# A change to a kernel

A Trainium2 kernel in raw Bass. Each change is traced through the code before it is run; then its result is given, and at the end why.

## The inputs

From the reference program:

~~~python
kernel_name = 'mk_lm_tower_d1_tok_ids768_r4_295233'
~~~

The reference program's inputs, by name, type and shape:

~~~text
x: int32 [32, 256]
mask_BS_i1_0: int32 [32, 256]
L0_tok_emb_word: float32 [8000, 192]
L0_tok_emb_pos: float32 [1024, 192]
L0_tok_emb_ln_s: float32 [192]
L0_tok_emb_ln_b: float32 [192]
L0_tok_Wq: float32 [4, 192, 192]
L0_tok_bq: float32 [4, 192]
L0_tok_Wk: float32 [4, 192, 192]
L0_tok_bk: float32 [4, 192]
L0_tok_Wv: float32 [4, 192, 192]
L0_tok_bv: float32 [4, 192]
L0_tok_Wo: float32 [4, 192, 192]
L0_tok_bo: float32 [4, 192]
L0_tok_ln1_s: float32 [4, 192]
L0_tok_ln1_b: float32 [4, 192]
L0_tok_W1: float32 [4, 192, 768]
L0_tok_b1: float32 [4, 768]
L0_tok_W2: float32 [4, 768, 192]
L0_tok_b2: float32 [4, 192]
L0_tok_ln2_s: float32 [4, 192]
L0_tok_ln2_b: float32 [4, 192]
L0_attn_W_attn: float32 [192, 576]
L0_attn_b_attn: float32 [576]
L0_attn_W_proj: float32 [192, 192]
L0_attn_b_proj: float32 [192]
L0_ffn_gate_weight: float32 [16, 192]
L0_ffn_Wg: float32 [16, 768, 192]
L0_ffn_Wu: float32 [16, 768, 192]
L0_ffn_Wd: float32 [16, 192, 768]
L0_ffn_Ws_g: float32 [384, 192]
L0_ffn_Ws_u: float32 [384, 192]
L0_ffn_Ws_d: float32 [192, 384]
~~~

## The kernel

This version passes the check below. Parts that the changes do not touch are left out, as marked.

~~~python
import numpy as np
import concourse.bass as bass
from concourse import mybir
from collections import namedtuple
from contextlib import ExitStack
F32 = mybir.dt.float32
BF16 = mybir.dt.bfloat16
I32 = mybir.dt.int32
ALU = mybir.AluOpType
ACT = mybir.ActivationFunctionType
AX = mybir.AxisListType.X
P = 128
D = 192
DC = 96
NH = 12
DH = 16
S = 256
W = 64
T = S // P
FF = 768
FC = FF // P
FS = 384
FSC = FS // P
E = 16
NST = 2
# ... lines 26 to 28 left out
SIG0 = D + D64
XROW = SIG0 + E
# ... lines 31 to 34 left out
ST = (0, 1)
BAND_COLS = [(0, 0, 192), (192, 64, 192)]
CAUSAL_Q = [(0, 0, 128), (128, 0, 256)]
CAUSAL_K = [(0, 0, 256), (256, 128, 128)]
SCOLS = 384
TOK_STACK_LINKS = 1
CAUSAL_STACK_LINKS = 7
# ... lines 42 to 48 stand in the diff
def constants():
    def cols(ranges, fn):
        m = np.zeros((P, SCOLS), np.float32)
        for t, (c, f0, w) in enumerate(ranges):
# ... lines 53 to 57 left out
    masks = np.stack([
# ... lines 59 to 78 left out
    before = same & (r[:, None] < r[None, :])
# ... lines 80 to 89 left out
def wait_apart(eng, sem, value, held, held_value):
    eng.lower_val(value)
    eng.wait_ge(held, held_value)
    eng.wait_ge(sem, value)
# ... lines 94 to 107 left out
class Phase:
# ... lines 109 to 112 left out
    def value(self, key, it, k=None):
        n = self.n[key]
        return it * n + ((n if k is None else k) + (key in self.lifted))
    def wait(self, eng, key, s, it, k=None):
        assert k != 0 or key in self.lifted, key
        eng.wait_ge(self.sem[key][s], self.value(key, it, k))
    def wait_apart(self, eng, key, s, it, k, held, held_value):
        wait_apart(eng, self.sem[key][s], self.value(key, it, k), held, held_value)
    def inc(self, ins, key, s):
        ins.then_inc(self.sem[key][s], 16 if key in ("h_in", "am_in", "h_st", "x_st", "y_st", "s_st", "xp", "mr", "mT") else 1)
def build(nc, a, out, B, L, V):
    ctx = ExitStack()
    with ctx:
        N = B * S
        NT = N // P
        PAIRS = B // NST
        NIT = L * PAIRS
        CAP = N // E * 2
        hbuf = nc.dram_tensor("hbuf", [(L + 1) * N + NST * S, D], F32, kind="Internal").ap()
# ... lines 132 to 134 left out
        ids_d = nc.dram_tensor("ids_d", [E, CAP], I32, kind="Internal").ap()
# ... lines 136 to 139 left out
def embed(nc, a, hbuf, am_d, B, V, HROWS):
    N = B * S
    NT = N // P
    G = 4
# ... lines 144 to 146 left out
    with ExitStack() as ctx:
# ... lines 148 to 172 left out
        def _(sp):
# ... lines 174 to 179 left out
            sp.dma_start(am_d[B:B + NST, :], mw[0][0:NST, 0:S]).then_inc(am_st, 16)
            for g in range(STEPS):
                sp.wait_ge(z_ok, g + 1)
                rows = hbuf[g * G * P:(g + 1) * G * P, :]
                sp.dma_start(rows.rearrange("(t p) d -> p t d", p=P), z[g % 2][:]).then_inc(z_out[g % 2], 16)
                if g == 0:
                    rows = hbuf[HROWS:HROWS + G * P, :]
                    sp.dma_start(rows.rearrange("(t p) d -> p t d", p=P), z[0][:]).then_inc(z_out[0], 16)
# ... lines 188 to 207 left out
        def _(dve):
            n = [0]
            def link(ins):
                n[0] += 1
                ins.then_inc(chain, 1)
                dve.wait_ge(chain, n[0])
# ... lines 214 to 222 left out
            src = 0
            for sh in (1, 2, 4, 8, 16, 32, 64):
# ... lines 225 to 228 left out
                src = 1 - src
# ... lines 230 to 233 left out
            def moments(g):
# ... lines 235 to 244 left out
                nc.vector.tensor_scalar(ve[u][:], mv[u][:, :, 1], 1e-12, None, ALU.add).then_inc(var_ok, 1)
# ... lines 246 to 263 left out
def tower(nc, a, hbuf, am_d, xs, sd, out, B, L):
    N = B * S
    NT = N // P
    PAIRS = B // NST
    NIT = L * PAIRS
    with ExitStack() as ctx:
# ... lines 270 to 272 left out
        banks = [ctx.enter_context(nc.psum_tensor(f"banks{s}", [P, 4, 512], F32)) for s in ST]
        bank = [[banks[s][:, i, :] for i in range(4)] for s in ST]
# ... lines 275 to 285 left out
        eye = sb("eye", [P, P], F32)
# ... lines 287 to 297 left out
        hT = sbs("hT", [DC, 2, S], F32)
        qk = sbs("qk", [P, T, 2, NH, DH], F32)
# ... lines 300 to 306 left out
        mx = sbs("mx", [P, T, NH], F32)
# ... lines 308 to 315 left out
        att = sbs("att", [P, T, D], F32)
        resid = sbs("resid", [P, T, D], F32)
        resid2 = sbs("resid2", [P, T, D], F32)
        h1 = sbs("h1", [P, T, D], F32)
        hout = sbs("hout", [P, T, D], F32)
# ... lines 321 to 324 left out
        gw = sb("gw", [DC, 2, E], F32)
        xr = sbs("xr", [P, T, XROW], F32)
        sig = sbs("sig", [P, T, E], F32)
        sT = sbs("sT", [E, S], F32)
        w_qk, w_v, w_back, w_ffn, w_bo = sem("w_qk"), sem("w_v"), sem("w_back"), sem("w_ffn"), sem("w_bo")
        c_in, c_ok, kb_ok, half_ok = sem("c_in"), sem("c_ok"), sem("kb_ok"), sem("half_ok")
# ... lines 331 to 336 left out
        tok = Phase(layer_sems, dict(
            common, am_in=16, wam=1, u_ps=1, hb=1, hb2=1, w1_ps=3, g=FC, w2_ps=1, r2=1, var2=1, rstd2=1, h2=1,
            h_st=16, sl=TOK_STACK_LINKS, fl=MAX_LINKS, bl=TOK_BACK_LINKS, b2=FFN_LINKS), "t",
            ("h1", "h1T", "r2", "h_st", "xp"))
        flat_tok = lambda x: x[:].rearrange("p t d -> p (t d)")
        flat_pT = lambda s: pT[s][:].rearrange("p a b -> p (a b)")
# ... lines 343 to 348 left out
        def pe_hidden_T(ph, pe, G, F, causal):
            s = G.s
            if F:
                ph.wait(pe, "mx", F.s, F.it, 5)
            ph.wait(pe, "x0" if causal else "h_in", s, G.it)
            ph.inc(pe_transposes((h1 if causal else hcur)[s], bank[s][0]), "hT_ps", s)
        def pe_qk(ph, pe, G, F):
            s = G.s
            ph.wait(pe, "hT", s, G.it)
            if F:
                ph.wait(pe, "mx", F.s, F.it)
            if G.wqk is not None:
                pe.wait_ge(w_qk, G.wqk)
            for t in range(T):
                for c in range(2):
# ... lines 364 to 375 stand in the diff
                for c in range(2):
                    last = nc.tensor.matmul(dst[:, t * D:(t + 1) * D], hTa[s][rows_of(c), c, t * P:(t + 1) * P],
                                            wv[rows_of(c), c, :], start=(c == 0), stop=(c == 1))
            ph.inc(last, "v_ps", s)
        def pe_scores1(ph, pe, F, K, h, masks, qcols, causal):
# ... lines 381 to 395 stand in the diff
            dst = bank[s][h % 4]
            nc.tensor.matmul(dst[:, 0:SCOLS], eyeb[:], maskb[:, masks, :], start=True, stop=False)
            for t, (c0, f0, w) in enumerate(qcols):
# ... lines 399 to 410 stand in the diff
                ph.wait(pe, "p", s, K.it, h - 1)
            dst = bank[s][h % 2]
            nc.tensor.matmul(dst[:, 0:SCOLS], eyeb[:], maskb[:, masks + 1, :], start=True, stop=False)
            for t, (c0, f0, w) in enumerate(kcols):
                last = nc.tensor.matmul(dst[:, c0:c0 + w], kT[s][:, h, t * P:(t + 1) * P],
                                        qT[s][:, h, f0:f0 + w], start=False, stop=(t == T - 1))
            ph.inc(last, "sc2", s)
        def pe_products(ph, pe, K, g, kcols):
# ... lines 419 to 422 left out
            dst = bank[s][2 + g // 2]
# ... lines 424 to 434 left out
        def pe_unkept(ph, pe, K):
            s = K.s
            ph.wait(pe, "wam", s, K.it)
            ph.wait(pe, "p", s, K.it, NH - 1)
# ... lines 439 to 444 left out
        def pe_output(ph, pe, K):
            s = K.s
            ph.wait(pe, "ot", s, K.it)
            for t in range(T):
                for g in range(3):
                    last = nc.tensor.transpose(bank[s][1 + t][:, g * P:(g + 1) * P],
                                               oT[s][:, g * S + t * P:g * S + (t + 1) * P], eye[:])
                ph.inc(last, "otT_ps", s)
        def pe_att_T(ph, pe, K):
            ph.wait(pe, "att", K.s, K.it)
            ph.inc(pe_transposes(att[K.s], bank[K.s][3]), "aT_ps", K.s)
        def pe_project(ph, pe, K):
            s = K.s
            ph.wait(pe, "aT", s, K.it)
            if K.wb is not None:
                pe.wait_ge(w_back, K.wb)
            for t in range(T):
                for c in range(2):
# ... lines 463 to 470 stand in the diff
        def pe_up(ph, pe, B, j):
            s = B.s
            if j == 0:
                ph.wait(pe, "h1T", s, B.it)
                pe.wait_ge(w_ffn, B.wf)
            for f in (2 * j, 2 * j + 1):
                for c in range(2):
                    last = nc.tensor.matmul(up_bank(s, j)[:, (f % 2) * S:(f % 2 + 1) * S],
                                            w1[:, c, f * P:(f + 1) * P], hT[s][:, c, :],
                                            start=(c == 0), stop=(c == 1))
            ph.inc(last, "w1_ps", s)
        def pe_down(ph, pe, K):
            s = K.s
            for t in range(T):
                for f in range(FC):
                    if t == 0 and f in (0, FC - 2, FC - 1):
                        ph.wait(pe, "g", s, K.it, max(FC - 2, f + 1))
                    last = nc.tensor.matmul(bank[1 - s][1][:, t * D:(t + 1) * D],
# ... lines 489 to 521 stand in the diff
        def pe_scores(ph, pe, V, F, K):
            causal = ph is not tok
# ... lines 524 to 530 stand in the diff
                    pe_products(ph, pe, K, PROD.index(i), kcols)
        def tensor_token(ph, pe, G, V, F, K, B):
            pe_scores(ph, pe, V, F, K)
            pe_hidden_T(ph, pe, G, F, False)
            if K:
                pe_unkept(ph, pe, K)
                pe_output(ph, pe, K)
            pe_qk(ph, pe, G, F)
# ... lines 539 to 545 stand in the diff
                for j in range(FC // 2):
                    pe_up(ph, pe, B, j)
            if K:
# ... lines 549 to 581 stand in the diff
            for t in range(T):
                ph.wait(act, "qk_ps", s, G.it, t + 1)
                ph.inc(nc.scalar.copy(stack[s][:, t].rearrange("p s h (m d) -> p (s h) m d", d=DH)[:, :, 0, :],
                                      bank[s][1 + t][:, 0:2 * D].rearrange("p (x d) -> p x d", d=DH)), "qh", s)
        def act_qk(ph, act, G):
            s = G.s
            for t in range(T):
                ph.wait(act, "qk_ps", s, G.it, t + 1)
                ph.inc(nc.scalar.copy(qk[s][:, t].rearrange("p s h d -> p (s h d)"), bank[s][1 + t][:, 0:2 * D]), "qk", s)
        def act_probabilities(ph, act, K):
            s = K.s
            for h in range(NH):
                ph.wait(act, "sc2", s, K.it, h + 1)
                if h >= NPT:
                    ph.wait(act, "pv", s, K.it, h - NPT + 1)
                ph.inc(nc.scalar.activation(pT[s][:, h % NPT, :], bank[s][h % 2][:, 0:SCOLS], ACT.Exp, scale=SCALE), "p", s)
            ph.wait(act, "pv", s, K.it, 8)
            nc.scalar.copy(oT[s][:, 0:2 * S], bank[s][2][:])
            ph.wait(act, "pv", s, K.it)
# ... lines 601 to 604 left out
        def act_att(ph, act, K):
            ph.wait(act, "aT_ps", K.s, K.it)
            ph.inc(nc.scalar.copy(hT[K.s][:], bank[K.s][3][0:DC, :]), "aT", K.s)
        def act_h1(ph, act, K):
            ph.wait(act, "h1T_ps", K.s, K.it)
            ph.inc(nc.scalar.copy(hT[K.s][:], bank[K.s][3][0:DC, :]), "h1T", K.s)
        def scalar_token(ph, act, G, V, F, K, B):
            if K:
                act_probabilities(ph, act, K)
            act_hidden(ph, act, G)
            act_top(ph, act, G)
# ... lines 616 to 622 stand in the diff
                for f in range(FC):
                    ph.wait(act, "w1_ps", s, B.it, f // 2 + 1)
                    ph.inc(nc.scalar.activation(flat_pT(s)[:, f * S:(f + 1) * S],
                                                up_bank(s, f // 2)[:, (f % 2) * S:(f % 2 + 1) * S],
# ... lines 627 to 656 stand in the diff
                self.base = turn.it * ph.n[key]
            def link(self, fn):
                if self.k:
                    self.wait()
                self.inc(fn())
            def inc(self, ins):
                self.k += 1
                ins.then_inc(self.ph.sem[self.key][self.s], 1)
            def wait(self):
                self.dve.wait_ge(self.ph.sem[self.key][self.s], self.base + self.k)
            def wait_apart(self, held, held_value):
                wait_apart(self.dve, self.ph.sem[self.key][self.s], self.base + self.k, held, held_value)
            def end(self):
                assert self.k == self.ph.n[self.key], (self.key, self.k)
# ... lines 671 to 682 left out
        def norm_scale(ch, it, x, dst, key, done=None, twice=False):
# ... lines 684 to 715 left out
        def rotary(eng, step, s, t):
            even_odd = lambda x, o: x[s][:, t].rearrange("p s h (i e) -> p (s h) i e", e=2)[:, :, :, o]
            heads = lambda x: x[s][:, t].rearrange("p s h d -> p (s h) d")
            step(lambda: eng.tensor_tensor(
                even_odd(rem, 0), even_odd(qk, 1), rope[:, t, 1, 0:8].unsqueeze(1).to_broadcast([P, 2 * NH, 8]),
                ALU.mult))
            step(lambda: eng.tensor_tensor(
                even_odd(rem, 1), even_odd(qk, 0), rope[:, t, 2, 0:8].unsqueeze(1).to_broadcast([P, 2 * NH, 8]),
                ALU.mult))
            step(lambda: eng.tensor_tensor(
                heads(qk), heads(qk), rope[:, t, 0, :].unsqueeze(1).to_broadcast([P, 2 * NH, DH]), ALU.mult))
            step(lambda: eng.tensor_tensor(heads(qk), heads(qk), heads(rem), ALU.add))
        def dve_stack(ph, dve, ch, F, kbcol, split):
            s = F.s
            flat = lambda x: x[:].rearrange("p t s h d -> p (t s h) d")
            sl = lambda i: stack[s][:].rearrange("p t s h (m d) -> p (t s h) m d", d=DH)[:, :, i, :]
            side = lambda w: stack[s][:, :, w].rearrange("p t h (m d) -> p t h m d", d=DH)
            ph.wait(dve, "qk", s, F.it)
            if split:
                ph.wait(dve, "xp", s, F.it, 0)
# ... lines 736 to 746 left out
        def dve_row_max(ph, dve, F, p, qcols):
            s = F.s
            ph.wait(dve, "sc1", s, F.it, 2 * p + 2)
            src, at = banks[s][:, 2 * (p % 2):2 * (p % 2) + 2, :], slice(2 * p, 2 * p + 2)
# ... lines 751 to 757 left out
        def dve_maxima(ph, dve, ch, F):
            s = F.s
            ph.wait(dve, "mx", s, F.it)
            ch.inc(nc.vector.tensor_scalar(mx[s][:], mx[s][:], M_FLOOR, None, ALU.max))
            ch.link(lambda: nc.vector.tensor_copy(mrow[s][:, :, 0:NH], mx[s][:]))
            ch.wait()
            ph.inc(nc.vector.tensor_tensor(mrow[s][:, :, NH:2 * NH], mx[s][:], mrow[s][:, :, 0:NH], ALU.subtract), "m", s)
            ch.end()
        def o_tokens(s, t):
            return bank[s][1 + t][:, 0:SCOLS].rearrange("p (h d) -> p h d", d=32)
        def dve_sums(ph, dve, ch, K, am):
            s = K.s
            ph.wait(dve, "otT_ps", s, K.it)
# ... lines 771 to 777 left out
        def dve_divide(ph, dve, ch, K, banded):
            s = K.s
            if not banded:
                ph.wait(dve, "y_st", s, K.it, 0)
# ... lines 782 to 793 left out
            ph.inc(nc.vector.tensor_tensor(flat_tok(att[s]), flat_tok(att[s]), bank[s][0][:, 0:2 * D], ALU.add), "att", s)
# ... lines 795 to 803 left out
        def vector_token(ph, dve, G, V, F, K, B):
# ... lines 805 to 807 left out
            if K:
                s = K.s
                bc = Chain(ph, dve, K, "bl")
# ... lines 811 to 816 left out
            if K:
# ... lines 818 to 820 left out
                bc.wait()
# ... lines 822 to 834 left out
            if B:
                s = B.s
                fc = Chain(ph, dve, B, "b2")
# ... lines 838 to 840 left out
                ph.inc(nc.vector.tensor_tensor(flat_tok(hout[s]), bank[1 - s][1][:, 0:2 * D], flat_tok(resid2[s]), ALU.add),
                       "r2", s)
                ph.wait(dve, "r2", s, B.it)
                norm_stats(fc, hout[s])
                norm_mean(fc)
                norm_var(fc, "var2", 1e-12)
                dve.wait_ge(w_ffn, B.wf)
# ... lines 848 to 854 stand in the diff
                    if p == 3:
# ... lines 856 to 867 stand in the diff
                ph.wait(dve, "x_st", s, K.it, 0)
                bc.wait()
                norm_stats(bc, hout[s])
# ... lines 871 to 896 stand in the diff
        def pool_residual(ph, pool, F, free):
            s = F.s
            pool.wait_ge(w_bo, F.wo)
            ph.wait(pool, "h_in", s, F.it)
            ph.wait(pool, free, s, F.it, 0)
            ph.inc(nc.gpsimd.tensor_tensor(resid[s][:], hcur[s][:],
                                           vbo[:].unsqueeze(1).to_broadcast([P, T, D]), ALU.add), "hb", s)
# ... lines 904 to 907 left out
        def pool_token(ph, pool, G, V, F, K, B):
            if F:
                pool_residual(ph, pool, F, "h1")
            if K:
                s = K.s
                pool_rstd(ph, pool, K, "var1", "rstd1")
                pool.wait_ge(w_back, K.wb)
                ph.wait(pool, "h1", s, K.it)
                ph.inc(nc.gpsimd.tensor_tensor(resid2[s][:], h1[s][:], B2.unsqueeze(1).to_broadcast([P, T, D]), ALU.add),
# ... lines 917 to 925 stand in the diff
            if G:
                s = G.s
                ph.wait(pool, "qk", s, G.it, 1)
                rc = Chain(ph, pool, G, "rot")
                rotary(nc.gpsimd, rc.link, s, 0)
                rc.end()
# ... lines 932 to 941 left out
        def token_layers(eng, half_of):
# ... lines 943 to 946 left out
            with eng.Fori(0, L) as l:
                with eng.Fori(0, PAIRS - 2) as i:
# ... lines 949 to 951 left out
                    half_of(tok, eng, turn(1, it + 2, i + 2, l), turn(0, it + 2, i + 2, l), turn(1, it + 1, i + 1, l),
                            turn(0, it + 1, i + 1, l), turn(1, it, i, l))
                n, it = PAIRS - 2, l * PAIRS + (PAIRS - 2)
                half_of(tok, eng, turn(0, it + 2, 0, l + 1), turn(1, it + 1, n + 1, l), turn(0, it + 1, n + 1, l),
                        turn(1, it, n, l), turn(0, it, n, l))
                half_of(tok, eng, turn(1, it + 2, 0, l + 1), turn(0, it + 2, 0, l + 1), turn(1, it + 1, n + 1, l),
                        turn(0, it + 1, n + 1, l), turn(1, it, n, l))
                half_of(tok, eng, turn(0, it + 3, 1, l + 1), turn(1, it + 2, 0, l + 1), turn(0, it + 2, 0, l + 1),
                        turn(1, it + 1, n + 1, l), turn(0, it + 1, n + 1, l))
                half_of(tok, eng, turn(1, it + 3, 1, l + 1), turn(0, it + 3, 1, l + 1), turn(1, it + 2, 0, l + 1),
# ... lines 962 to 978 stand in the diff
            nc.vector.tensor_copy(maskb[:], maskf[:]).then_inc(c_ok, 1)
            nc.vector.memset(kb[:, NT:], 0.0).then_inc(c_ok, 1)
            nc.vector.tensor_scalar(kb[:, 0:NT], kb_i[:], 0, -NEG_KEY, ALU.is_gt, ALU.mult).then_inc(kb_ok, 1)
            dve.wait_ge(kb_ok, 1)
            nc.vector.tensor_scalar(kb[:, 0:NT], kb[:, 0:NT], NEG_KEY, None, ALU.add).then_inc(c_ok, 1)
# ... lines 984 to 998 left out
        with nc.Block() as block:
            @block.sync
            def _(sp):
                sp.dma_start(eye[:], a["c_eye"]).then_inc(c_in, 16)
                sp.dma_start(maskf[:], a["c_masks"].rearrange("m p c -> p m c")).then_inc(c_in, 16)
                sp.dma_start(window[:], a["c_window"]).then_inc(c_in, 16)
                sp.dma_start(rope[:], a["c_rope"]).then_inc(c_in, 16)
                sp.dma_start(kb_i[:], a["mask"].rearrange("b (t p) -> p (b t)", p=P), allow_slow_non_contiguous=True).then_inc(c_in, 16)
                sp.dma_start(amc[:], am_d[0:B, :].rearrange("b (t p) -> p (b t)", p=P), allow_slow_non_contiguous=True).then_inc(c_in, 16)
                def load_h(it_in, s):
                    rows = hbuf[bass.ds(it_in * (NST * S) + s * S, S), :]
# ... lines 1010 to 1012 left out
                def load_hidden(F):
                    s = F.s
                    tok.wait_apart(sp, "hb", s, F.it, None, c_in, 96)
                    load_h(F.it + 1, s)
                def transposes(V, K):
# ... lines 1018 to 1020 left out
                    tok.wait_apart(sp, "stk", s, V.it, None, c_in, 96)
                    if K:
                        tok.wait(sp, "sc2", K.s, K.it)
                    sp.wait_ge(c_in, 96)
# ... lines 1025 to 1027 left out
                def load_masks(F):
                    tok.wait_apart(sp, "wam", F.s, F.it, None, c_in, 96)
                    load_am(F.pair + 1, F.s)
                def store(B):
                    s = B.s
                    tok.wait_apart(sp, "h2", s, B.it, None, c_in, 96)
                    rows = hbuf[bass.ds((B.it + PAIRS) * (NST * S) + s * S, S), :]
                    tok.inc(sp.dma_start(rows.rearrange("(t p) d -> p t d", p=P), hout[s][:]), "h_st", s)
                def load_qk(l):
                    sp.dma_start(wqk[:], a["wqkv"][bass.ds(l, 1), :, :, 0:2 * D].rearrange("o p c n -> (o p) c n")).then_inc(w_qk, 16)
                def load_v(l):
                    sp.dma_start(wv[:], a["wqkv"][bass.ds(l, 1), :, :, 2 * D:3 * D].rearrange("o p c n -> (o p) c n")).then_inc(w_v, 16)
                def load_bo(l):
                    sp.dma_start(vbo[:], a["vec"][bass.ds(l, 1), 3 * D:4 * D].to_broadcast([P, D])).then_inc(w_bo, 16)
                def load_back(l):
                    sp.dma_start(wo[:], a["wo"][bass.ds(l, 1)].rearrange("o p c n -> (o p) c n")).then_inc(w_back, 16)
                    sp.dma_start(vec[:], a["vec"][bass.ds(l, 1), 4 * D:7 * D].to_broadcast([P, 3 * D])).then_inc(w_back, 16)
                def load_ffn(l):
                    for dst, key in ((w1, "w1"), (w2, "w2")):
                        sp.dma_start(dst[:], a[key][bass.ds(l, 1)].rearrange("o p c n -> (o p) c n")).then_inc(w_ffn, 16)
                    sp.dma_start(vec2[:], a["vec"][bass.ds(l, 1), 7 * D:9 * D].to_broadcast([P, 2 * D])).then_inc(w_ffn, 16)
                    sp.dma_start(b1[:], a["b1"][bass.ds(l, 1)].rearrange("o p n -> (o p) n")).then_inc(w_ffn, 16)
# ... lines 1050 to 1070 left out
                with sp.Fori(0, L) as l:
# ... lines 1072 to 1076 left out
                    tok.wait_apart(sp, "qk", 1, it + 1, None, c_in, 96)
                    load_qk(l + 1)
                    half(turn(1, it + 1, n + 1, l), turn(0, it + 1, -1, l), turn(1, it, n, l), turn(0, it, n, l))
                    tok.wait_apart(sp, "v", 1, it + 1, None, c_in, 96)
# ... lines 1081 to 1088 left out
                    tok.wait_apart(sp, "hb2", 1, it + 1, None, c_in, 96)
# ... lines 1090 to 1097 left out
                for s in ST:
# ... lines 1099 to 1101 left out
                    sp.wait_ge(tok.sem["xp"][s], 32 * (NIT + 2 - s) + 1)
# ... lines 1103 to 1117 left out
            @block.tensor
            def _(pe):
                pe.wait_ge(c_ok, 9)
                token_layers(pe, tensor_token)
# ... lines 1122 to 1129 stand in the diff
            def _(sp):
                sp.dma_start(gw[:], a["gw"]).then_inc(c_in, 16)
# ... lines 1132 to 1138 stand in the diff
                        ph.wait(sp, "hb", s, F.it)
                        load_h(F.it + 1, s)
                    if V:
                        s = V.s
                        if K:
                            sp.lower_val(ph.value("sc2", K.it))
                        ph.wait_apart(sp, "stk", s, V.it, None, c_in, 16 * 7)
                        if K:
                            ph.wait(sp, "sc2", K.s, K.it)
                        sp.wait_ge(c_in, 16 * 7)
                        for t in range(T):
                            ph.inc(sp.dma_start_transpose(qkT[s][:, :, t * P:(t + 1) * P],
# ... lines 1151 to 1164 stand in the diff
                causal_layer(sp, sync_half, car)
                for s in ST:
                    for key, n in (("h_in", PAIRS + 1), ("x_st", PAIRS), ("s_st", PAIRS), ("y_st", PAIRS), ("xp", 2 * PAIRS),
                                   ("mr", PAIRS), ("mT", PAIRS)):
                        sp.wait_ge(car.sem[key][s], 16 * n + (key in car.lifted))
            @block.gpsimd
            def _(pool):
                for s in ST:
                    input_rstd(car, pool, s, 0)
                causal_layer(pool, pool_causal, car)
            @block.scalar
            def _(act):
                act.wait_ge(c_in, 16 * 7)
                causal_layer(act, scalar_causal, car)
            @block.vector
            def _(dve):
                dve.wait_ge(c_in, 16 * 7)
# ... lines 1182 to 1186 left out
            def _(pe):
                pe.wait_ge(c_in, 16 * 7)
                causal_layer(pe, tensor_causal, car)
def choose(nc, a, sd, ids_d, N, CAP):
    SEG = P // E
    LEN = N // SEG
# ... lines 1193 to 1195 left out
    with ExitStack() as ctx:
        sb = lambda name, shape, dt: ctx.enter_context(nc.sbuf_tensor("sel_" + name, shape, dt))
        sem = Semaphores(nc)
        sc = sb("sc", [P, LEN], F32)
        same = sb("same", [P, P], F32)
        before = sb("before", [P, P], F32)
# ... lines 1202 to 1207 left out
        eye = sb("eye_c", [P, P], F32)
# ... lines 1209 to 1241 left out
        def _(sp):
            sp.dma_start(sc[:], sd.rearrange("e (s n) -> (e s) n", n=LEN)).then_inc(tab_in, 16)
            for dst, key in ((same, "c_same"), (before, "c_before"), (bits, "c_bits"), (iota, "c_iota"),
                             (partc, "c_part"), (tilec, "c_tile"), (eye, "c_eye")):
                sp.dma_start(dst[:], a[key]).then_inc(tab_in, 16)
            with sp.Fori(0, E // 2) as i:
                for u in range(2):
                    sp.wait_ge(idi_ok[u], i + 2)
                    dst = ids_d[bass.ds(i * 2 + u, 1), :].rearrange("o (h l) -> (o h) l", l=32)
                    sp.dma_start(dst, ids_i[u][:]).then_inc(ids_st[u], 16)
            for u in range(2):
                sp.wait_ge(ids_st[u], 16 * (E // 2) + 1)
        @block.vector
        def _(dve):
# ... lines 1256 to 1261 left out
            with dve.Fori(0, 30) as k:
# ... lines 1263 to 1271 left out
                nc.vector.scalar_tensor_tensor(out=thr[:], in0=cand[:], scalar=flag[:], in1=thr[:],
                                               op0=ALU.mult, op1=ALU.max).then_inc(thr_ok, 1)
            dve.wait_ge(thr_ok, 31)
            n = [0]
            def link(ins):
                n[0] += 1
                ins.then_inc(chain, 1)
                dve.wait_ge(chain, n[0])
            link(nc.vector.tensor_scalar(gt[:], sc[:], thr[:], 0.0, ALU.is_gt, ALU.add, accum_out=cnts[:, 0:1]))
            link(nc.vector.tensor_scalar(eq[:], sc[:], thr[:], 0.0, ALU.is_equal, ALU.add, accum_out=cnts[:, 1:2]))
            nc.vector.tensor_tensor_scan(scan[:], ones[:], eq[:], 0.0, ALU.mult, ALU.add).then_inc(blk_in, 1)
# ... lines 1283 to 1308 left out
            def tables(i):
                for u in range(2):
                    dve.wait_ge(idp_ok[u], i + 1)
                    rows = bass.ds((i * 2 + u) * SEG, SEG)
# ... lines 1313 to 1321 left out
                nc.vector.tensor_tensor(oh_lo[1][:, :, 1, :], oh_lo[1][:, :, 0, :],
                                        tileb[:].unsqueeze(2).to_broadcast([P, NTILE, 32]), ALU.mult).then_inc(oc[1], 1)
                for u in range(2):
# ... lines 1325 to 1328 left out
                    nc.vector.tensor_scalar(oh_lo[u][:, :, 0, :], oh_lo[u][:, :, 0, :], partc[:], None,
                                            ALU.mult).then_inc(oh_ok[u], 1)
            def read_ids(i):
# ... lines 1332 to 1334 left out
                for u in range(2):
                    dve.wait_ge(if_ok[u], i + 1)
                    dve.wait_ge(ids_st[u], i * 16 + 1)
                    nc.vector.scalar_tensor_tensor(out=ids_i[u][:], in0=ps_id[u][0:32, 32:64], scalar=float(P),
                                                   in1=ids_f[u][:], op0=ALU.mult, op1=ALU.add).then_inc(idi_ok[u], 1)
# ... lines 1340 to 1345 left out
        def _(pool):
            with pool.Fori(0, E // 2) as i:
                pool.wait_ge(oc[0], i + 1)
                nc.gpsimd.tensor_tensor(oh_lo[0][:, :, 1, :], oh_lo[0][:, :, 0, :],
                                        tileb[:].unsqueeze(2).to_broadcast([P, NTILE, 32]), ALU.mult).then_inc(by_tile, 1)
# ... lines 1351 to 1385 left out
def experts(nc, a, xs, ids_d, out, N, CAP):
    G = CAP // P
    HALF = 512
    NHALF = CAP // HALF
    y_out = out.rearrange("b s d -> (b s) d")
    U = (0, 1)
    with ExitStack() as ctx:
        sb = lambda name, shape, dt: ctx.enter_context(nc.sbuf_tensor("exp_" + name, shape, dt))
        sem = Semaphores(nc)
        eye = sb("eye_x", [P, P], F32)
# ... lines 1396 to 1402 left out
        sg = [sb(f"sg{u}", [P, HALF], F32) for u in U]
        yb = [sb(f"yb{u}", [P, G, D], F32) for u in U]
        ps_x = [ctx.enter_context(nc.psum_tensor(f"ps_x{i}", [P, 512], F32)) for i in range(2)]
        ps_g = [ctx.enter_context(nc.psum_tensor(f"ps_g{i}", [P, 512], F32)) for i in range(2)]
        ps_u = [ctx.enter_context(nc.psum_tensor(f"ps_u{i}", [P, 512], F32)) for i in range(2)]
# ... lines 1408 to 1414 left out
        y_st = sem("x_yst")
# ... lines 1416 to 1421 left out
        def _(sp):
            sp.dma_start(eye[:], a["c_eye"]).then_inc(eye_in, 16)
            def load(e, u):
                one = bass.ds(e, 1)
                sp.dma_start(idx[u][:], ids_d[one, :].rearrange("o (p g) -> (o p) g", g=G)).then_inc(i_in[u], 16)
                for dst, key in ((wg, "ewg"), (wu, "ewu"), (wd, "ewd")):
                    sp.dma_start(dst[u][:], a[key][one].rearrange("o p c n -> (o p) c n")).then_inc(w_in[u], 16)
            for u in U:
                load(u, u)
            with sp.Fori(0, E // 2 - 1) as i:
                for u in U:
                    sp.wait_ge(y_st, (i * 2 + u + 1) * (16 * G))
                    load(i * 2 + u + 2, u)
            sp.wait_ge(y_st, 16 * G * E)
        @block.gpsimd
        def _(pool):
# ... lines 1438 to 1443 left out
            def scatter(i, u):
                if not (isinstance(i, int) and i * 2 + u == 0):
                    pool.wait_ge(y_st, (i * 2 + u) * (16 * G))
# ... lines 1447 to 1516 left out
        def _(pe):
# ... lines 1518 to 1529 left out
            def gate_up(i, u):
# ... lines 1531 to 1534 left out
                def piece(n, c, top, start, stop):
# ... lines 1536 to 1541 left out
                    w, dst = ((wu, ps_u) if n % 2 else (wg, ps_g))
                    rows = slice(0, D64) if top else slice(D64, P)
# ... lines 1544 to 1588 left out
def kernel(**inputs):
# ... lines 1590 to 1592 left out
    tok = {k[len("L0_tok_"):]: v for k, v in g.items() if k.startswith("L0_tok_")}
    B = g["x"].shape[0]
    L = tok["Wq"].shape[0]
    V = tok["emb_word"].shape[0]
# ... lines 1597 to 1630 left out
~~~

## The check

Each version is built for the chip and then run in the instruction-level simulator with its race detector on. The run must end, and the outputs must be finite and agree with the reference within bounds. A version can fail by a data race, a semaphore race, a deadlock, NaN or inf, wrong values, a read of memory that it has not written, or a refusal by the build. The simulator fills memory that was never written with NaN and refuses most reads of bytes that still belong to an earlier tile. The race detector takes semaphore waits and drains, with what follows from them, as order. Queue order serves between TensorE's matmuls and transposes, except in the row-tile case below; on another engine it does not order a compute instruction's write after an earlier compute instruction's read, whatever the distance. It also counts as data races, when nothing orders them, two engines on one PSUM bank and 32-partition quadrant, reads included; two matmuls from different row tiles of one tiling mode into one bank and quadrant; and two Pool instructions in which different Q7 cores both read or both write the same 16 partitions, the cores being counted from each operand's start partition. A wait on an engine's compute instruction covers its earlier compute instructions. Most reads of SBUF or PSUM bytes last written under another tensor's name are refused, padding included.

## Change 1, to the kernel above

~~~diff
--- before.py
+++ after.py
@@ -42,7 +42,8 @@
 MAX_LINKS = 2
 TOK_BACK_LINKS = 7
 FFN_LINKS = 3
-CAUSAL_BACK_LINKS = 6
+CAUSAL_BACK_LINKS = 5
+SCORE_LINKS = 1
 Turn = namedtuple("Turn", "s it pair wqk wv wo wb wf")
 PROD = (6, 10, 13)
 LEAD = 2
@@ -364,12 +365,9 @@
                     last = nc.tensor.matmul(bank[s][1 + t][:, 0:2 * D], hTa[s][rows_of(c), c, t * P:(t + 1) * P],
                                             wqk[rows_of(c), c, :], start=(c == 0), stop=(c == 1))
                 ph.inc(last, "qk_ps", s)
-        def pe_v(ph, pe, V, G, F, dst):
+        def pe_v(ph, pe, V):
             s = V.s
-            if F and ph is not tok:
-                ph.wait(pe, "mx", F.s, F.it, 5)
-            if G and ph is not tok:
-                ph.wait(pe, "hT", G.s, G.it)
+            dst = bank[s][0]
             if V.wv is not None:
                 pe.wait_ge(w_v, V.wv)
             for t in range(T):
@@ -381,15 +379,13 @@
             s = F.s
             if h == 0:
                 ph.wait(pe, "xp", s, F.it)
-            if causal and h == 0:
-                ph.wait(pe, "sT", s, F.it, 0)
-            if causal and h == 3:
-                ph.wait(pe, "y", s, F.it, 0)
-            if not causal and h == 0:
+            if h == 0:
                 ph.wait(pe, "v", s, F.it)
-            if not causal and h == 1 and K:
-                ph.wait(pe, "r2", K.s, K.it, 0)
-            if not causal and h == 3:
+            if causal and h == 0 and K:
+                ph.wait(pe, "sT", K.s, K.it, 0)
+            if h == 1 and K:
+                ph.wait(pe, "y" if causal else "r2", K.s, K.it, 0)
+            if h == 3:
                 ph.wait(pe, "h1T", s, F.it, 0)
             if h >= 4 and h % 2 == 0:
                 ph.wait(pe, "mx", s, F.it, h // 2 - 1)
@@ -399,12 +395,10 @@
                 last = nc.tensor.matmul(dst[:, c0:c0 + w], qT[s][:, h, t * P:(t + 1) * P],
                                         kT[s][:, h, f0:f0 + w], start=False, stop=(t == T - 1))
             ph.inc(last, "sc1", s)
-        def pe_scores2(ph, pe, K, V, F, h, masks, kcols, causal):
+        def pe_scores2(ph, pe, K, V, h, masks, kcols):
             s = K.s
             if h == 1 and V:
                 ph.wait(pe, "qk", V.s, V.it)
-            if h == 0 and F and causal:
-                ph.wait(pe, "v", F.s, F.it)
             if h == 0:
                 ph.wait(pe, "mT", s, K.it)
             if h >= 2:
@@ -463,8 +457,10 @@
                     last = nc.tensor.matmul(bank[s][1][:, t * D:(t + 1) * D], hT[s][:, c, t * P:(t + 1) * P],
                                             wo[:, c, :], start=(c == 0), stop=(c == 1))
             ph.inc(last, "wo_ps", s)
-        def pe_h1_T(ph, pe, K, src):
+        def pe_h1_T(ph, pe, K, src, scored=None):
             ph.wait(pe, "h1", K.s, K.it)
+            if scored:
+                ph.wait(pe, "ex", scored.s, scored.it)
             ph.inc(pe_transposes(src[K.s], bank[K.s][3]), "h1T_ps", K.s)
         def up_bank(s, j):
             return (bank[s][0], bank[s][3], bank[1 - s][2])[j]
@@ -489,33 +485,39 @@
                                             flat_pT(s)[:, f * S + t * P:f * S + (t + 1) * P], w2[:, f, :],
                                             start=(f == 0), stop=(f == FC - 1))
             ph.inc(last, "w2_ps", s)
-        def pe_shared_up(ph, pe, K, f):
-            s = K.s
+        def pe_logits(ph, pe, B):
+            s = B.s
+            ph.wait(pe, "h1T", s, B.it)
+            for t in range(T):
+                for c in range(2):
+                    last = nc.tensor.matmul(bank[1 - s][3][:, t * E:(t + 1) * E], hT[s][:, c, t * P:(t + 1) * P], gw[:, c, :],
+                                            start=(c == 0), stop=(c == 1))
+            ph.inc(last, "lg_ps", s)
+        def pe_shared_up(ph, pe, B, f):
+            s = B.s
             if f == 0:
-                ph.wait(pe, "h1T", s, K.it)
-                for t in range(T):
-                    for c in range(2):
-                        last = nc.tensor.matmul(bank[s][3][:, 480 + t * E:480 + (t + 1) * E],
-                                                hT[s][:, c, t * P:(t + 1) * P], gw[:, c, :],
-                                                start=(c == 0), stop=(c == 1))
-                ph.inc(last, "lg_ps", s)
+                ph.wait(pe, "h1T", s, B.it)
             for side in range(2):
                 for c in range(2):
-                    last = nc.tensor.matmul(bank[s][f][:, side * S:(side + 1) * S],
+                    last = nc.tensor.matmul(up_bank(s, f)[:, side * S:(side + 1) * S],
                                             w1[:, c, side * FS + f * P:side * FS + (f + 1) * P],
                                             hT[s][:, c, :], start=(c == 0), stop=(c == 1))
             ph.inc(last, "sh_ps", s)
-        def pe_shared_down(ph, pe, K):
-            s = K.s
-            ph.wait(pe, "sig", s, K.it)
-            ph.wait(pe, "sh", s, K.it, 1)
+        def pe_scores_T(ph, pe, B, V):
+            s = B.s
+            ph.wait(pe, "sig", s, B.it)
+            if V:
+                ph.wait(pe, "v", V.s, V.it)
             for t in range(T):
-                last = nc.tensor.transpose(bank[s][0][0:E, t * P:(t + 1) * P], xr[s][:, t, SIG0:XROW], eye[:])
+                last = nc.tensor.transpose(bank[1 - s][0][0:E, t * P:(t + 1) * P], xr[s][:, t, SIG0:XROW], eye[:])
             ph.inc(last, "sT_ps", s)
-            ph.wait(pe, "sh", s, K.it)
+        def pe_shared_down(ph, pe, B):
+            s = B.s
             for t in range(T):
                 for f in range(FSC):
-                    last = nc.tensor.matmul(bank[s][3][:, t * D:(t + 1) * D],
+                    if t == 0:
+                        ph.wait(pe, "sh", s, B.it, f + 1)
+                    last = nc.tensor.matmul(bank[1 - s][1][:, t * D:(t + 1) * D],
                                             flat_pT(s)[:, (FSC + f) * S + t * P:(FSC + f) * S + (t + 1) * P],
                                             w2[:, f, :], start=(f == 0), stop=(f == FSC - 1))
             ph.inc(last, "dn_ps", s)
@@ -524,7 +526,7 @@
             qcols, kcols, masks = (CAUSAL_Q, CAUSAL_K, 2) if causal else (BAND_COLS, BAND_COLS, 0)
             for i in range(NH + LEAD):
                 if K and i < NH:
-                    pe_scores2(ph, pe, K, V, F, i, masks, kcols, causal)
+                    pe_scores2(ph, pe, K, V, i, masks, kcols)
                 if F and i >= LEAD:
                     pe_scores1(ph, pe, F, K, i - LEAD, masks, qcols, causal)
                 if K and i in PROD:
@@ -539,7 +541,7 @@
             if K:
                 pe_att_T(ph, pe, K)
             if V:
-                pe_v(ph, pe, V, G, F, bank[V.s][0])
+                pe_v(ph, pe, V)
             if K:
                 pe_project(ph, pe, K)
             if B:
@@ -549,33 +551,40 @@
                 pe_h1_T(ph, pe, K, h1)
             if B:
                 pe_down(ph, pe, B)
-        def tensor_causal(ph, pe, G, V, F, K):
+        def tensor_causal(ph, pe, G, V, F, K, B):
             pe_scores(ph, pe, V, F, K)
+            if V:
+                pe_v(ph, pe, V)
             if G:
                 pe_hidden_T(ph, pe, G, F, True)
             if K:
                 pe_output(ph, pe, K)
-            if V:
-                pe_v(ph, pe, V, G, F, bank[1 - V.s][0])
-            if K:
-                pe_att_T(ph, pe, K)
-                pe_project(ph, pe, K)
             if G:
                 pe_qk(ph, pe, G, F)
             if K:
-                pe_h1_T(ph, pe, K, xr)
-                for f in range(FSC):
-                    pe_shared_up(ph, pe, K, f)
-                pe_shared_down(ph, pe, K)
-        def act_v(ph, act, V, K, causal, src):
+                pe_att_T(ph, pe, K)
+            if B:
+                pe_shared_up(ph, pe, B, 0)
+            if K:
+                pe_project(ph, pe, K)
+            if B:
+                pe_logits(ph, pe, B)
+                pe_shared_up(ph, pe, B, 1)
+                pe_shared_up(ph, pe, B, 2)
+            if K:
+                pe_h1_T(ph, pe, K, xr, B)
+            if B:
+                pe_scores_T(ph, pe, B, V)
+                pe_shared_down(ph, pe, B)
+        def act_v(ph, act, V, K, causal):
             s = V.s
             ph.wait(act, "v_ps", s, V.it)
             if K:
-                ph.wait(act, "otT_ps", K.s, K.it)
+                ph.wait(act, "pv", K.s, K.it)
                 if not causal:
                     ph.wait(act, "u_ps", K.s, K.it)
             ph.inc(nc.scalar.copy(vaug[s][:, :, :, 0:DH],
-                                  src[:, 0:2 * D].rearrange("p (t h d) -> p t h d", t=T, h=NH)), "v", s)
+                                  bank[s][0][:, 0:2 * D].rearrange("p (t h d) -> p t h d", t=T, h=NH)), "v", s)
         def act_top(ph, act, G):
             s = G.s
             ph.wait(act, "xp", s, G.it, 0)
@@ -616,7 +625,7 @@
             if K:
                 act_att(ph, act, K)
             if V:
-                act_v(ph, act, V, K, False, bank[V.s][0])
+                act_v(ph, act, V, K, False)
             if B:
                 s = B.s
                 act.wait_ge(w_ffn, B.wf)
@@ -627,30 +636,30 @@
                                                 ACT.Gelu, bias=b1[:, f:f + 1]), "g", s)
             if K:
                 act_h1(ph, act, K)
-        def scalar_causal(ph, act, G, V, F, K):
+        def scalar_causal(ph, act, G, V, F, K, B):
             if K:
                 act_probabilities(ph, act, K)
+            if V:
+                act_v(ph, act, V, K, True)
             if G:
                 act_hidden(ph, act, G)
-            if V:
-                act_v(ph, act, V, K, True, bank[1 - V.s][0])
+                act_qk(ph, act, G)
             if K:
                 act_att(ph, act, K)
-            if G:
-                act_qk(ph, act, G)
-            if K:
-                s = K.s
-                act_h1(ph, act, K)
-                ph.wait(act, "lg_ps", s, K.it)
-                ph.inc(nc.scalar.activation(sig[s][:], bank[s][3][:, 480:512].rearrange("p (t e) -> p t e", e=E),
+            if B:
+                s = B.s
+                ph.wait(act, "lg_ps", s, B.it)
+                ph.inc(nc.scalar.activation(sig[s][:], bank[1 - s][3][:, 0:T * E].rearrange("p (t e) -> p t e", e=E),
                                             ACT.Exp, scale=-1.0), "ex", s)
                 for f in range(FSC):
-                    ph.wait(act, "sh_ps", s, K.it, f + 1)
-                    ph.inc(nc.scalar.activation(flat_pT(s)[:, f * S:(f + 1) * S], bank[s][f][:, 0:S], ACT.Silu),
-                           "sg", s)
-                ph.wait(act, "sT_ps", s, K.it)
-                ph.wait(act, "s_st", s, K.it, 0)
-                ph.inc(nc.scalar.copy(sT[s][:], bank[s][0][0:E, 0:S]), "sT", s)
+                    ph.wait(act, "sh_ps", s, B.it, f + 1)
+                    ph.inc(nc.scalar.activation(flat_pT(s)[:, f * S:(f + 1) * S], up_bank(s, f)[:, 0:S], ACT.Silu), "sg", s)
+            if K:
+                act_h1(ph, act, K)
+            if B:
+                ph.wait(act, "sT_ps", s, B.it)
+                ph.wait(act, "s_st", s, B.it, 0)
+                ph.inc(nc.scalar.copy(sT[s][:], bank[1 - s][0][0:E, 0:S]), "sT", s)
         class Chain:
             def __init__(self, ph, dve, turn, key):
                 self.ph, self.dve, self.key, self.s, self.k = ph, dve, key, turn.s, 0
@@ -848,7 +857,7 @@
                 norm_center(fc, hout[s], L2S)
                 norm_finish(fc, B.it, hout[s], "rstd2", L2B, "h2")
                 fc.end()
-        def vector_causal(ph, dve, G, V, F, K):
+        def vector_causal(ph, dve, G, V, F, K, B):
             if F:
                 for p in range(NH // 2):
                     dve_row_max(ph, dve, F, p, CAUSAL_Q)
@@ -856,12 +865,18 @@
                         input_norm_begin(ph, dve, F._replace(it=F.it + 1))
                     if p == 4:
                         input_norm_end(ph, dve, F._replace(it=F.it + 1))
-                dve_maxima(ph, dve, Chain(ph, dve, F, "fl"), F)
             if K:
                 s = K.s
                 bc = Chain(ph, dve, K, "bl")
                 dve_sums(ph, dve, bc, K, None)
                 dve_divide(ph, dve, bc, K, False)
+            if F:
+                dve_maxima(ph, dve, Chain(ph, dve, F, "fl"), F)
+            if G:
+                sc = Chain(ph, dve, G, "sl")
+                ph.wait(dve, "qk", G.s, G.it)
+                rotary(nc.vector, sc.link, G.s, 1)
+            if K:
                 ph.wait(dve, "wo_ps", s, K.it)
                 ph.wait(dve, "hb", s, K.it)
                 bc.inc(nc.vector.tensor_tensor(flat_tok(hout[s]), bank[s][1][:, 0:2 * D], flat_tok(resid[s]), ALU.add))
@@ -871,26 +886,27 @@
                 norm_mean(bc)
                 norm_var(bc, "var1", 1e-5)
                 norm_scale(bc, K.it, hout[s], xr[s][:, :, 0:D], "rstd1", "h1", twice=True)
-                ph.wait(dve, "ex", s, K.it)
-                bc.link(lambda: nc.vector.tensor_scalar(sig[s][:], sig[s][:], 1.0, None, ALU.add))
-                bc.wait()
-                ph.inc(nc.vector.reciprocal(xr[s][:, :, SIG0:XROW], sig[s][:]), "sig", s)
+                bc.end()
+            if B:
+                b = B.s
+                gc = Chain(ph, dve, B, "b2")
+                ph.wait(dve, "ex", b, B.it)
+                gc.inc(nc.vector.tensor_scalar(sig[b][:], sig[b][:], 1.0, None, ALU.add))
+                gc.wait()
+                ph.inc(nc.vector.reciprocal(xr[b][:, :, SIG0:XROW], sig[b][:]), "sig", b)
+                gc.end()
                 for f in range(FSC):
-                    ph.wait(dve, "sg", s, K.it, f + 1)
-                    ph.inc(nc.vector.tensor_tensor(flat_pT(s)[:, (FSC + f) * S:(FSC + f + 1) * S],
-                                                   flat_pT(s)[:, f * S:(f + 1) * S], bank[s][f][:, S:2 * S], ALU.mult),
-                           "sh", s)
+                    ph.wait(dve, "sg", b, B.it, f + 1)
+                    ph.inc(nc.vector.tensor_tensor(flat_pT(b)[:, (FSC + f) * S:(FSC + f + 1) * S],
+                                                   flat_pT(b)[:, f * S:(f + 1) * S], up_bank(b, f)[:, S:2 * S], ALU.mult),
+                           "sh", b)
             if G:
-                g = G.s
-                sc = Chain(ph, dve, G, "sl")
-                ph.wait(dve, "qk", g, G.it)
-                rotary(nc.vector, sc.link, g, 1)
-                ph.wait(dve, "rot", g, G.it)
+                ph.wait(dve, "rot", G.s, G.it)
                 dve_stack(ph, dve, sc, G, kb[:, NT:NT + T], True)
-            if K:
-                ph.wait(dve, "dn_ps", s, K.it)
-                ph.inc(nc.vector.tensor_tensor(flat_tok(att[s]), bank[s][3][:, 0:2 * D], flat_tok(hout[s]), ALU.add), "y", s)
-                bc.end()
+            if B:
+                ph.wait(dve, "dn_ps", b, B.it)
+                ph.wait(dve, "y_st", b, B.it, 0)
+                ph.inc(nc.vector.tensor_tensor(flat_tok(att[b]), bank[1 - b][1][:, 0:2 * D], flat_tok(hout[b]), ALU.add), "y", b)
         def input_rstd(ph, pool, s, it):
             ph.wait(pool, "var0", s, it)
             ph.inc(nc.gpsimd.tensor_tensor(rstd[s][:], ve[s][:], half[:], ALU.pow), "rstd0", s)
@@ -917,9 +933,9 @@
                        "hb2", s)
             if B:
                 pool_rstd(ph, pool, B, "var2", "rstd2")
-        def pool_causal(ph, pool, G, V, F, K):
+        def pool_causal(ph, pool, G, V, F, K, B):
             if F:
-                pool_residual(ph, pool, F, "y")
+                pool_residual(ph, pool, F, "h1")
                 input_rstd(ph, pool, F.s, F.it + 1)
             if K:
                 pool_rstd(ph, pool, K, "var1", "rstd1")
@@ -962,17 +978,18 @@
                         turn(0, it + 2, 0, l + 1), turn(1, it + 1, n + 1, l))
         def causal_layer(eng, half_of, ph):
             seq = lambda s, i: Turn(s, i, i, None, None, 16 * (L + 1), None, None)
-            half_of(ph, eng, seq(0, 0), None, None, None)
-            half_of(ph, eng, seq(1, 0), seq(0, 0), None, None)
-            half_of(ph, eng, seq(0, 1), seq(1, 0), seq(0, 0), None)
+            half_of(ph, eng, seq(0, 0), None, None, None, None)
+            half_of(ph, eng, seq(1, 0), seq(0, 0), None, None, None)
+            half_of(ph, eng, seq(0, 1), seq(1, 0), seq(0, 0), None, None)
+            half_of(ph, eng, seq(1, 1), seq(0, 1), seq(1, 0), seq(0, 0), None)
             with eng.Fori(0, PAIRS - 2) as i:
-                half_of(ph, eng, seq(1, i + 1), seq(0, i + 1), seq(1, i), seq(0, i))
-                half_of(ph, eng, seq(0, i + 2), seq(1, i + 1), seq(0, i + 1), seq(1, i))
+                half_of(ph, eng, seq(0, i + 2), seq(1, i + 1), seq(0, i + 1), seq(1, i), seq(0, i))
+                half_of(ph, eng, seq(1, i + 2), seq(0, i + 2), seq(1, i + 1), seq(0, i + 1), seq(1, i))
             n = PAIRS - 1
-            half_of(ph, eng, seq(1, n), seq(0, n), seq(1, n - 1), seq(0, n - 1))
-            half_of(ph, eng, None, seq(1, n), seq(0, n), seq(1, n - 1))
-            half_of(ph, eng, None, None, seq(1, n), seq(0, n))
-            half_of(ph, eng, None, None, None, seq(1, n))
+            half_of(ph, eng, None, seq(1, n), seq(0, n), seq(1, n - 1), seq(0, n - 1))
+            half_of(ph, eng, None, None, seq(1, n), seq(0, n), seq(1, n - 1))
+            half_of(ph, eng, None, None, None, seq(1, n), seq(0, n))
+            half_of(ph, eng, None, None, None, None, seq(1, n))
         def setup_dve(dve):
             dve.wait_ge(c_in, 16 * 6)
             nc.vector.tensor_copy(eyeb[:], eye[:]).then_inc(c_ok, 1)
@@ -1122,8 +1139,9 @@
         layer_sems.close()
         car = Phase(sem, dict(
             common, x0=1, var0=1, rstd0=1, hb=1, lg_ps=1, ex=1, sig=1, sh_ps=3, sg=3, sh=3, sT_ps=1, sT=1,
-            dn_ps=1, y=1, x_st=16, s_st=16, y_st=16, nl=2, rot=4, sl=CAUSAL_STACK_LINKS, fl=MAX_LINKS, bl=CAUSAL_BACK_LINKS), "c",
-            ("y", "sT", "s_st", "x_st", "y_st", "xp"))
+            dn_ps=1, y=1, x_st=16, s_st=16, y_st=16, nl=2, rot=4, sl=CAUSAL_STACK_LINKS, fl=MAX_LINKS, bl=CAUSAL_BACK_LINKS,
+            b2=SCORE_LINKS), "c",
+            ("h1", "h1T", "y", "sT", "s_st", "x_st", "y_st", "xp"))
         y_out = out.rearrange("b s d -> (b s) d")
         with nc.Block() as block:
             @block.sync
@@ -1132,7 +1150,7 @@
                 def load_h(i, s):
                     rows = hbuf[bass.ds(i * (NST * S) + (L * N + s * S), S), :]
                     car.inc(sp.dma_start(hcur[s][:], rows.rearrange("(t p) d -> p t d", p=P)), "h_in", s)
-                def sync_half(ph, sp, G, V, F, K):
+                def sync_half(ph, sp, G, V, F, K, B):
                     if F:
                         s = F.s
                         ph.wait(sp, "x0", s, F.it)
@@ -1151,14 +1169,14 @@
                                                           stack[s][:, t].rearrange("p w h k -> p (w h k)")), "xp", s)
                     if F:
                         sp_maxima(ph, sp, F, c_in, 16 * 7)
-                    if K:
-                        s = K.s
-                        rows = bass.ds(K.it * (NST * S) + s * S, S)
-                        ph.wait(sp, "sig", s, K.it)
+                    if B:
+                        s = B.s
+                        rows = bass.ds(B.it * (NST * S) + s * S, S)
+                        ph.wait(sp, "sig", s, B.it)
                         ph.inc(sp.dma_start(xs[rows, :].rearrange("(t p) d -> p t d", p=P), xr[s][:]), "x_st", s)
-                        ph.wait_apart(sp, "sT", s, K.it, None, c_in, 16 * 7)
+                        ph.wait_apart(sp, "sT", s, B.it, None, c_in, 16 * 7)
                         ph.inc(sp.dma_start(sd[:, rows], sT[s][:]), "s_st", s)
-                        ph.wait(sp, "y", s, K.it)
+                        ph.wait(sp, "y", s, B.it)
                         ph.inc(sp.dma_start(y_out[rows, :].rearrange("(t p) d -> p t d", p=P), att[s][:]), "y_st", s)
                 for s in ST:
                     load_h(0, s)
~~~

### Trace

1. The diff, in its order.
- Constants: `CAUSAL_BACK_LINKS` 6→5, `SCORE_LINKS` = 1.
- `pe_v`: destination is now `bank[V.s][0]`; the `mx` and `hT` waits go.
- `pe_scores1`: waits at h = 0, 1, 3 become shared, on `v`, `y`/`r2`, `h1T`; the `sT` wait stays causal. `pe_scores2` loses its `v` wait.
- `pe_h1_T`: optional `ex` wait. New `pe_logits` (`bank[1-s][3]`) and `pe_scores_T` (`bank[1-s][0]`). Shared up uses `up_bank`, shared down `bank[1-s][1]`.
- `tensor_causal`, `scalar_causal`, `vector_causal`, `pool_causal`, `sync_half`: a fifth turn B takes the expert-side work. `act_v` waits `pv` instead of `otT_ps`.
- `causal_layer`: five-turn schedule. `car`: `b2` key, `h1` and `h1T` lifted.

2. Chain counts. The causal "bl" chain lost the one `bc.link` on `sig`, so 6→5 matches. `gc` makes one `inc`, then `wait`, then the reciprocal, which goes to "sig"; k = 1 = `SCORE_LINKS`. "sl" keeps the same calls, only `rotary` earlier. No mismatch.

3. Stage layout. In a steady half G = (0,2), V = (1,1), F = (0,1), K = (1,0), B = (0,0). Write s for G, F, B and o for V, K. Banks of o: scores2 in 0 and 1, products in 2 and 3, v in 0, otT in 1 and 2, aT in 3, wo in 1, then B's `up_bank(s,2)` = bank[o][2], logits bank[o][3], h1T bank[o][3], sT bank[o][0], dn bank[o][1].

4. Does moving `pe_v` to bank[o][0] meet an exp read? Head 10 of scores2 uses bank[o][0]. The last product group, at i = 13, consumes probabilities of the last heads; its wait is in unprinted lines, but products cannot be right without `p`. `act_v` writes `vaug[V.s]`, which K's products read; `pv` covers them. No fault on the printed lines.

5. Does B's hT survive G? `act_hidden` serves `pe_qk`, which reads `hTa`; B reads `hT[s]`, written by `act_h1` in the previous half, and `act_att` writes `hT[o]`. Separate buffers.

6. Are logits and h1T apart in bank[o][3]? `pe_project` waits `aT` before logits, and `pe_h1_T` waits `ex` of B, which is the logits read. Act issues `ex` and the Silus before `act_h1`, and PE issues logits and shared up before `pe_h1_T`, so no cycle. For bank[o][1], `pe_h1_T` waits `h1`, after DVE read wo, before `pe_shared_down`. That closes.

7. Reuse of `att`, `hout`, `resid`. y of B writes `att[b]` after `y_st` at 0; the next K on that side waits `y_st` at 0 in `dve_divide`, which also places it after the `hout` read. `pool_residual` waits `h1` at F.it, 0, whose increment follows DVE's read of `resid`. Ordered.

8. Who frees the bank holding the transposed scores? `pe_scores_T` writes bank[1-b][0]; Act reads it in `nc.scalar.copy(sT[s][:], bank[1 - s][0][0:E, 0:S])`. In the next half F lies on side 1-b and `pe_scores1` at h = 0 has `if causal and h == 0 and K: ph.wait(pe, "sT", K.s, K.it, 0)`. K there is one turn after the old B on the same side, so the value names exactly that copy. The steady halves are ordered by it. That wait exists only where F and K both exist.

9. The tail, with n = PAIRS-1:
- Half X: F = (1,n), K = (0,n), B = (1,n-1). sT in bank[0][0].
- Half Y: K = (1,n), B = (0,n). F is None, so no `sT` wait. B's `pe_shared_up(.,0)` writes bank[0][0]. PE has waited `p` of K = (1,n) first, and those exps follow half X's sT copy on Act; a wait on an engine's compute instruction covers its earlier compute instructions. Ordered. Y's `pe_scores_T` then writes bank[1][0].
- Half Z: B = (1,n) only. PE's first instruction group is `pe_shared_up(ph, pe, B, 0)`, into `up_bank(1,0)` = bank[1][0].

10. What stands between Y's Act read of bank[1][0] and Z's PE write of it? After `pe_scores_T` in Y, PE runs `pe_shared_down`, waiting `sh` of (0,n) at 1, 2, 3. `sh` comes from DVE, which waited `sg` of (0,n). In `scalar_causal` the Silus precede `act_h1`, which precedes the sT copy, so `sh` says nothing of the copy. In Z the only PE wait is `ph.wait(pe, "h1T", 1, n)`. Its producer is `act_h1(K)` in Y, issued on Act just before `ph.wait(act, "sT_ps"...)`, `ph.wait(act, "s_st"...)` and the copy. It too is earlier than the copy.

11. Could the `sig` or `v` waits in `pe_scores_T` help? They come before the transpose itself. `sT` is waited by PE only in `pe_scores1`, absent in Y and Z; the sync engine waits for that of (0,n), but nothing that PE waits for there follows that wait. So PE's matmul to bank[1][0], all quadrants, is unordered with Act's read of partitions 0 to 15 of that bank. The Trainium skill's PSUM page states that TensorE writing and ScalarE reading one bank and quadrant at once is a collision, and here even the same bytes (columns 0 to 255) are touched.

12. Other tail accesses, briefly. Z's dn goes to bank[0][1] and Y's dn sits in bank[1][1], which Z does not touch. Z's `up_bank(1,1)` = bank[1][3] held h1T, freed by the `h1T` wait. Logits in bank[0][3] overwrite Y's shared up f = 1, freed by `sh`. Only bank[1][0] is open.

13. Weighing. No cycle of waits, count mismatch or unwritten operand showed up. The missing order in the last half is structural: it depends on no unseen line, since `tensor_causal`, `scalar_causal`, `pe_shared_up` and `act_h1` are printed whole. The forecast is a data race on bank[1][0] between the last shared-up matmul and the copy of the previous turn's transposed scores.

Verdict before the run: it fails with a data race (chance of passing: 8 in 100).

### Result

The version failed with a data race.

~~~text
PsumBankConflict: PSUM bank conflict (core 0): PE WRITE(banks1) and the earlier Activation READ(banks1) both use PSUM bank 4, partitions 0-31, and nothing orders them: the earlier instruction is Activation instruction #4154 and engine PE is only synchronized with Activation instructions through #4153.
Prior Instruction I-5693 : ACT TensorCopy wait:S[c_s_st0]>=241 out=[dt.float32@sT0_set:[[256, 16], [1, 256]]] in=[dt.float32@banks1_set:[[2048, 16], [1, 256]]]  update:S[c_sT0]++1
Current Instruction I-7676 :  PE Matmult wait:S[c_h1T1]>=17 out=[dt.float32@banks1_set:[[2048, 128], [1, 256]]] in=[dt.float32@hT1_set:[[512, 96], [1, 256]], dt.float32@w1_set:[[1536, 96], [1, 128]]] start_tensor_calc=True stop_tensor_calc=False tile_size=(128, 128) tile_position=(0, 0) 
~~~

## Trying a fix

Step 10 found this. The read is the (0,n) `sT0` copy, its `c_s_st0` wait of 241 = 15·16 + 1; the matmul waits only `c_h1T1` at 17 = 15 + 2. `act_h1` is Activation #4153, the copy #4154. The repair makes `pe_shared_up` wait for that `sT`.

~~~diff
--- before.py
+++ after.py
@@ -498,4 +498,5 @@
             if f == 0:
                 ph.wait(pe, "h1T", s, B.it)
+                ph.wait(pe, "sT", 1 - s, B.it, s)
             for side in range(2):
                 for c in range(2):
~~~

Side 1 waits for the `sT` of (0, it), side 0 for that of (1, it-1): always the previous B, whose transposed scores lay in `bank[s][0]`. Key `sT` is lifted, so k = 0 is allowed. The copy needs only an earlier transpose and an earlier store, so no cycle appears, and the next increment on that side follows this wait through PE. The other tail banks look covered by `att`, `sh` and `h1T`; unprinted lines are the remaining risk. Chance of passing: 87 in 100.

The patched version passed the check.

The run confirms that the added `sT` wait removes the race; the patched version was not run on a chip. It cures the fault. In the halves with `F` and `K` it repeats the value that `pe_scores1` already waits for, so it gives up no overlap there. The forecast's "always the previous B" fails once: B = (0,0) has none, and the wait at 1 asks only for the lift. No other place to mend shows.

## Why change 1 failed

The deciding rule is that of the check and of the Trainium skill's PSUM page: a TensorE write and a ScalarE read of one bank and quadrant must be ordered. Before the change the transpose stood in `bank[s][0]`, so consecutive turns used different banks. A chip is exposed to a collision or overwritten scores; whether timing lets it occur is not run.

The trace in hindsight. The forecast was right, by the right cause. Steps 9 to 11 decided it, and they hold; in step 10 "the only PE wait" is to be read up to the first write of half Z, since PE waits `sig` and `sh` later in that half.

Step 13 is false in "the last shared-up matmul": the pair names the first one, f = 0, with `start_tensor_calc=True`.

Step 4 leaned on left-out lines for the wait of the last product group. The patched version keeps that `pe_v` placement, the bank sharing of steps 6 and 12 and the buffer reuse of step 7 unchanged, so their closings stand under this check.

To carry over. When a software pipeline gains a stage whose PSUM scratch moves to the other side's bank, trace the drain halves where a turn is None, and find which wait still orders PE's next write after the last read of that bank.
